# A change to a kernel

A Trainium2 kernel in raw Bass. Each change is traced through the code before it is run; then its result is given, and at the end why.

## The inputs

From the reference program:

~~~python
kernel_name = 'mk_conv_attn_hybrid_d2_conv_nchw512_r2_a7524b'
~~~

The reference program's inputs, by name, type and shape:

~~~text
x: float32 [2, 256, 32, 32]
L0_conv_norm_w: float32 [256]
L0_conv_norm_b: float32 [256]
L0_conv_wq: float32 [256, 256]
L0_conv_bq: float32 [256]
L0_conv_wk: float32 [256, 256]
L0_conv_bk: float32 [256]
L0_conv_wv: float32 [256, 256]
L0_conv_bv: float32 [256]
L0_conv_wp: float32 [256, 256]
L0_conv_bp: float32 [256]
L1_attn_Wq: float32 [256, 256]
L1_attn_bq: float32 [256]
L1_attn_Wk: float32 [256, 256]
L1_attn_bk: float32 [256]
L1_attn_Wv: float32 [256, 256]
L1_attn_bv: float32 [256]
L1_attn_Wo: float32 [256, 256]
L1_attn_bo: float32 [256]
L1_ffn_Wg: float32 [256, 8]
L1_ffn_bg: float32 [8]
L1_ffn_W1: float32 [8, 256, 384]
L1_ffn_b1: float32 [8, 384]
L1_ffn_W2: float32 [8, 384, 256]
L1_ffn_b2: float32 [8, 256]
~~~

## The kernel

This version passes the check below. Parts that the changes do not touch are left out, as marked.

~~~python
from contextlib import ExitStack
import numpy as np
import concourse.bass as bass
from concourse import mybir
ALU = mybir.AluOpType
ACT = mybir.ActivationFunctionType
AX_X = mybir.AxisListType.X
F32 = mybir.dt.float32
F16 = mybir.dt.float16
U32 = mybir.dt.uint32
P = 128
B = 2
C = 256
CC = C // P
N = 1024
NT = N // P
HALF = N // 2
QUARTER = N // 4
HEADS = 8
# ... lines 20 to 25 left out
T = B * N
TT = T // P
TILES = 2 * TT + E - 1
# ... lines 29 to 32 left out
ODD, EVEN = 4 * HALF, 2 * QUARTER
# ... lines 34 to 37 left out
def dft_constants():
# ... lines 39 to 49 left out
    o0, io0 = rows(1 + 2 * k, HALF, False)
    o1, io1 = rows(1 + 2 * (k + P), HALF, False)
    e, ie = rows(2 + 4 * k, QUARTER, False)
    z, iz = rows(4 * k, QUARTER, True)
    def forward(parts, length):
        m = np.concatenate(parts, 0).T
# ... lines 56 to 58 left out
    fwd = np.concatenate([forward(o0 + o1, HALF), forward(e, QUARTER), forward(z, QUARTER)], 1)
# ... lines 60 to 70 left out
    route[:, TILES:2 * TILES] = 3 * T + P * tile[None, :] + p[:, None]
# ... lines 72 to 81 left out
def conv_attn_moe_kernel(nc, g, out, debug=None):
    with ExitStack() as ctx:
        def sb(name, shape, dt=F32):
            return ctx.enter_context(nc.sbuf_tensor(name, shape, dt))
        def sem(name):
            return ctx.enter_context(nc.semaphore(name))
# ... lines 88 to 95 left out
        ps = ctx.enter_context(nc.psum_tensor("ps", [P, 8, 512], F32))
        psS = ps[:, 0:2, :].rearrange("p a n -> p (a n)")
        psV = ps[:, 2:6, :].rearrange("p a n -> p (a n)").rearrange("p (j c) -> p j c", c=C)
# ... lines 99 to 102 left out
        ident, blockdiag = const[:, 0:P], const[:, P:2 * P]
# ... lines 104 to 134 left out
        x_sb = [view(l0, 24 * b, [CC, N], F32) for b in range(B)]
        h = [[view(l0, 24 * b + 8 + 4 * i, [CC, N], F16) for i in range(2)] for b in range(B)]
        z = [[view(l0, 24 * b + 16 + 4 * i, [CC, N], F16) for i in range(2)] for b in range(B)]
        bn = sb("bn", [P, B * CC, 2, 6])
        mv = sb("mv", [P, B * CC, 2])
        gn = sb("gn", [P, 8, B * CC])
# ... lines 141 to 147 left out
        sm = sb("sm", [P, 5, B * NT])
        t1 = sb("t1", [P, B, NT, C])
# ... lines 150 to 163 left out
        val = [sb(f"val{b}", [P, NT, C]) for b in range(B)]
# ... lines 165 to 198 left out
        for n in range(B * NT):
# ... lines 200 to 210 left out
        def bank(f):
            return ps[:, bank_of(f), :]
# ... lines 213 to 216 left out
        filled, v_taken, a_taken, high_made = sem("filled"), sem("v_taken"), sem("a_taken"), sem("high_made")
        sums_full, sums_taken = sem("sums_full"), sem("sums_taken")
# ... lines 219 to 222 left out
        s_full, s_exp = sem("s_full"), sem("s_exp")
        x_in = [sem(f"x_in{q}") for q in range(B * CC)]
        w_in, aw_in, small_in, late_in, const_in, fwd_in = sem("w_in"), sem("aw_in"), sem("small_in"), sem("late_in"), sem("const_in"), sem("fwd_in")
        inv32_in, inv_in = sem("inv32_in"), sem("inv_in")
        rows_ready, mean_ready, spread_ready, affine_ready = sem("rows_ready"), sem("mean_ready"), sem("spread_ready"), sem("affine_ready")
        h32_ready, h0_low, h1_high, h1_low = sem("h32_ready"), sem("h0_low"), sem("h1_high"), sem("h1_low")
        bias_ready, p_high, p_low, u_ready = sem("bias_ready"), sem("p_high"), sem("p_low"), sem("u_ready")
        var_ready, rstd_ready, xf32_ready, xf_high, xf_ready = (sem(n) for n in ("var_ready", "rstd_ready", "xf32_ready", "xf_high", "xf_ready"))
        spec_ready, peak_ready, exp_ready, weight_ready = (sem(n) for n in ("spec_ready", "peak_ready", "exp_ready", "weight_ready"))
        y_ready, y_high, y_low = sem("y_ready"), sem("y_high"), sem("y_low")
        cx_high, cx_low0, cx_low1 = sem("cx_high"), sem("cx_low0"), sem("cx_low1")
        shift_ready = sem("shift_ready")
        yn_ready, t_bo = sem("yn_ready"), sem("t_bo")
        crossed, wh_ready, vi_weighed = sem("crossed"), sem("wh_ready"), sem("vi_weighed")
        v_step = sem("v_step")
        root_ready = sem("root_ready")
        out_sem = sem("out_sem")
        consts_made = sem("consts_made")
        ACTV = nc.scalar.activation
        V, PL, PE = nc.vector, nc.gpsimd, nc.tensor
        xrows = nc.dram_tensor("token_rows_dram", (T, 2 * C), F16).ap()
        yrows = nc.dram_tensor("expert_rows_dram", (2 * T + TILES * P, C), F32).ap()
        late_consts = uT[:, :, :].rearrange("p a c -> p (a c)")
        small_a, small_b = (u[i][:, :, :].rearrange("p a c -> p (a c)").bitcast(F32) for i in range(2))
        const16 = late_consts[:, 0:2 * P + TT].bitcast(F16)
        ident16, before, all_ones, iota128 = (const16[:, k * P:(k + 1) * P] for k in range(4))
        token_id = const16[:, 4 * P:]
        route_f32 = late_consts[:, 2 * P + TT:2 * P + TT + 2 * TILES + TT + E * TT]
        iota_tile, spare_row = route_f32[:, 0:TILES], route_f32[:, TILES:2 * TILES]
        thresholds, scan_mask = route_f32[:, 2 * TILES:2 * TILES + TT], route_f32[:, 2 * TILES + TT:]
        wg_sb = sb("wg_sb", [P, CC, E])
        mean_of_all = sb("mean_of_all", [P, P])
        b1_sb = sb("b1_sb", [P, E, HC])
        b2_all = qk[:, :, C:2 * C]
        stage = [view(prep, 3 * i, [CC * H], F32) for i in range(2)]
        experts = view(l0, 0, [E, 4 * CC * H], F16)
        yn16 = [val[b][:, :, :].rearrange("p a c -> p (a c)").bitcast(F16).rearrange("p (a c) -> p a c", a=NT) for b in range(B)]
        tT = [view(l0, 0, [CC, N], F32), view(work, 8, [CC, N], F32)]
        sc, mx = (small_a[:, k * P:(k + 1) * P].rearrange("p (j e) -> p j e", e=E) for k in range(2))
        gidx = small_b[:, 0:P].bitcast(U32).rearrange("p (j e) -> p j e", e=E)
        gt = small_b[:, P:P + 4 * TT].rearrange("p (k j) -> p k j", k=4)
        cum = small_b[:, P + 4 * TT:P + 4 * TT + 4 * E].rearrange("p (k e) -> p k e", k=4)
        rt = view(work, 0, [6, TT * E], F32)
        oh = view(work, 3, [3, TT * E], F16)
        oh32 = view(work, 4, [2, TT * E], F32)
        slot = view(work, 5, [3, 2 * TT], F32)
        slot_u = view(work, 5.5, [3, 2 * TT], F32).bitcast(U32)
        onehot_p = view(tiles, 8, [2 * TT, P], F16)
        onehot_t = view(tiles, 0, [2 * TT, 2 * TILES], F16)
        pf = view(work, 6, [5, TILES], F32)
        idx = sb("idx", [P, 2, TILES], U32)
        wcmp = view(work, 7, [TILES * E + TILES + TILES], F16)
        gx = view(late, 0, [6, 2 * C], F16)
# ... lines 276 to 281 stand in the diff
        psy = [ps[:, 4, 0:C], ps[:, 5, 0:C]]
        ygot = view(l0, 0, [2, TT, C], F32)
        outT = view(l0, 32, [B * CC, N], F32)
        tt = t1[:, :, :, :].rearrange("p b j c -> p (b j) c")
        ffn_in, b1_in, b2_in = sem("ffn_in"), sem("b1_in"), sem("b2_in")
        stage_in = [sem("stage_in0"), sem("stage_in1")]
        we_high, we_low = sem("we_high"), sem("we_low")
        row_high, row_low, row_out = sem("row_high"), sem("row_low"), sem("row_out")
# ... lines 290 to 303 stand in the diff
            for b in range(B):
                for k in range(CC):
                    sp.dma_start(x_sb[b][:, k, :], g["x"][b].rearrange("(k p) a b -> k p (a b)", p=P)[k]).then_inc(x_in[b * CC + k], 16)
                if b == 0:
                    sp.dma_start(const[:, :], g["const_f32"]).then_inc(const_in, 16)
                    for n, name in enumerate(["L0_conv_norm_w", "L0_conv_norm_b", "L0_conv_bq", "L0_conv_bk", "L0_conv_bv"]):
                        sp.dma_start(cols[:, n, :], g[name].rearrange("(k p) -> p k", p=P), allow_slow_non_contiguous=True).then_inc(small_in, 16)
            for i, name in enumerate(["fwd_hi", "fwd_lo"]):
                sp.dma_start(fwd[i][:, :], g[name]).then_inc(fwd_in, 16)
            for i, name in enumerate(["inv_hi", "inv_lo"]):
                sp.dma_start(inv[i][:, :], g[name]).then_inc(inv_in, 16)
            sp.wait_ge(sums_full, B * NT)
            sp.dma_start(inv32, g["inv_f32"]).then_inc(inv32_in, 16)
            sp.dma_start(wg_sb[:, :, :], g["L1_ffn_Wg"].rearrange("(k p) e -> p k e", p=P)).then_inc(ffn_in, 16)
            for e in range(E):
                sp.dma_start(b1_sb[:, E - 1 - e, :], g["L1_ffn_b1"][e].rearrange("(k p) -> p k", p=P), allow_slow_non_contiguous=True).then_inc(b1_in, 16)
            def stage_load(n):
                if n == 0:
                    sp.wait_ge(filled, FIRST[f"U{B * NT - 1}"] + 1)
                if n >= 2:
                    sp.wait_ge(we_low, n - 1)
                w = g["L1_ffn_W2" if n % 2 else "L1_ffn_W1"][n // 2].rearrange("(k p) h -> p k h", p=P)
                sp.dma_start(stage[n % 2].rearrange("p (k h) -> p k h", k=HC if n % 2 else CC), w).then_inc(stage_in[n % 2], 16)
            for n in range(2):
                stage_load(n)
            sp.wait_ge(sums_full, B * NT)
            sp.wait_ge(u_ready, B * NT)
            sp.dma_start(const16, g["const_f16"]).then_inc(ffn_in, 16)
            sp.dma_start(route_f32, g["route_f32"]).then_inc(ffn_in, 16)
            for n in range(2, 8):
                stage_load(n)
            sp.wait_ge(spec_ready, B)
            for e in range(E):
                sp.dma_start(b2_all[:, E - 1 - e, :], g["L1_ffn_b2"][e].partition_broadcast(P)).then_inc(b2_in, 16)
            for b in range(B):
                for n in range(8, 14) if b == 0 else range(14, 16):
                    stage_load(n)
                sp.wait_ge(row_low, b + 1)
                sp.dma_start(xrows[b * N:(b + 1) * N, :].rearrange("(j p) c -> p j c", p=P), yn16[b]).then_inc(row_out, 16)
            for k in range(4):
                sp.wait_ge(scattered[k], 16 * len(range(k, TILES, 4)))
# ... lines 345 to 357 stand in the diff
            PL.memset(mean_of_all[:, :], 1.0 / C).then_inc(consts_made, 1)
            pool.dma_start(bp_all[:, :], g["L0_conv_bp"].partition_broadcast(P)).then_inc(late_in, 16)
            pool.dma_start(bo_all[:, :], g["L1_attn_bo"].partition_broadcast(P)).then_inc(late_in, 16)
            pool.dma_start(bg_all[:, :], g["L1_ffn_bg"].partition_broadcast(P)).then_inc(late_in, 16)
            for n, name in enumerate(["bq", "bk", "bv"]):
                pool.dma_start(qkv_row[:, n * C:(n + 1) * C], g[f"L1_attn_{name}"].rearrange("(a n) -> a n", a=1)).then_inc(late_in, 16)
            pool.wait_ge(consts_made, 2)
            def group_root(b):
                wait_taken(pool, fills(f"gn{b}")[1])
                PL.tensor_tensor(gn[:, 3, b * CC:(b + 1) * CC], gn[:, 5, b * CC:(b + 1) * CC], half_neg[:, 0:CC], ALU.pow).then_inc(root_ready, 1)
            group_root(0)
            def rstd(n):
                pool.wait_ge(var_ready, n + 1)
                PL.tensor_tensor(trs[:, 1, :], trs[:, 0, :], half_neg[:, :], ALU.pow).then_inc(rstd_ready, 1)
            for n in range(B * NT):
                if n in (4, 5):
                    k = n - 4
                    pool.wait_ge(h1_high, k + 1)
                    PL.tensor_tensor(h[1][1][:, k, :], h32[:, k, :], h[1][0][:, k, :], ALU.subtract).then_inc(h1_low, 1)
                pool.wait_ge(p_high, n + 1)
                if n >= 2:
                    pool.wait_ge(sums_full, n - 1)
                PL.tensor_tensor(Pt[1][:, n % 2, :], prob[:, n % 2, :], Pt[0][:, n % 2, :], ALU.subtract).then_inc(p_low, 1)
                if n == 1:
                    group_root(1)
                if n == 8:
                    rstd(0)
            def expert_low(n):
                pool.wait_ge(we_high, n + 1)
                o = (n % 2) * 2 * CC * H
                PL.tensor_tensor(experts[:, E - 1 - n // 2, o + CC * H:o + 2 * CC * H], stage[n % 2],
                                 experts[:, E - 1 - n // 2, o:o + CC * H], ALU.subtract).then_inc(we_low, 1)
            def rows_low(b):
                pool.wait_ge(row_high, b + 1)
                PL.tensor_tensor(yn16[b][:, :, C:2 * C], yn, yn16[b][:, :, 0:C], ALU.subtract).then_inc(row_low, 1)
            def cross_products(b):
                wait_taken(pool, fills(f"Q{b}")[-1])
                for n, (qi, ki) in enumerate([(1, 0), (0, 1)]):
# ... lines 396 to 438 left out
            pool.wait_ge(row_out, 16 * B)
            pool.wait_ge(idx_ready, 1)
            for i in range(TILES + 7):
# ... lines 442 to 448 left out
                if s >= 0:
                    pool.wait_ge(y_taken, s + 1)
                    pool.indirect_dma_start(yrows, bass.IndirectOffsetOnAxis(idx[:, 1, s:s + 1], 0), ysb[:, s % 4, :], None).then_inc(scattered[s % 4], 16)
            for n, q in enumerate(POOL_PAIRS):
                pool.wait_ge(weighed, n + 1)
                js = slice(2 * q, 2 * q + 2)
                PL.tensor_tensor(ygot[:, 0, js, :], ygot[:, 0, js, :], ygot[:, 1, js, :], ALU.add).then_inc(pool_added, 1)
                pool.wait_ge(pool_added, n + 1)
                PL.tensor_tensor(tt[:, js, :], tt[:, js, :], ygot[:, 0, js, :], ALU.add).then_inc(pool_combined, 1)
        @block.scalar
        def _(act):
# ... lines 460 to 465 left out
            def make_high(f, dst, src, **kw):
                act.wait_ge(filled, f + 1)
                ACTV(dst, src, ACT.Identity, **kw).then_inc(high_made, 1)
            def take(f, dst, src, **kw):
                act.wait_ge(filled, f + 1)
                ACTV(dst, src, ACT.Identity, **kw).then_inc(a_taken, 1)
# ... lines 472 to 475 left out
            def normalise(b):
# ... lines 477 to 479 left out
                for k in range(CC):
                    q = b * CC + k
                    ACTV(h32[:, k, :], x_sb[b][:, k, :], ACT.Identity, bias=gn[:, 7, q:q + 1],
                         scale=gn[:, 6, q:q + 1]).then_inc(h32_ready, 1)
            def z_high(b, m):
                wait_taken(act, FIRST["small"])
                for half in range(2):
                    f = FIRST[f"G{b}_{m}"] + half
                    make_high(f, z[b][0][:, m, half * 512:(half + 1) * 512], bank(f), bias=gq[:, m:m + 1])
# ... lines 489 to 492 left out
            def xf_hi(b):
                for i, part in enumerate((slice(0, 4), slice(4, 8))):
                    act.wait_ge(xf32_ready, 2 * b + i + 1)
                    ACTV(xf[0][:, part, :], xf32[b][:, part, :], ACT.Identity).then_inc(xf_high, 1)
# ... lines 497 to 503 left out
            def delays(b):
                act.wait_ge(peak_ready, b + 1)
                ACTV(dspace[b][2][0:HEADS, :], dspace[b][0][0:HEADS, :], ACT.Exp, bias=top[:, 16:17], scale=1.0 / (N * DK)).then_inc(exp_ready, 1)
            def y_hi(b):
                for i in range(2):
                    act.wait_ge(y_ready, 2 * b + i + 1)
                    ACTV(Y[0][:, i::2, :], Y32[:, i::2, :], ACT.Identity).then_inc(y_high, 1)
            def cx_hi(b):
                for m in range(CC):
                    wait_taken(act, FIRST[f"I{b}"] + 2 * m + 1)
                    ACTV(cx[0][:, m, :], cx32[:, m, :], ACT.Identity).then_inc(cx_high, 1)
            def expert_high(n):
                act.wait_ge(stage_in[n % 2], 16 * (n // 2 + 1))
                if n == 0:
                    act.wait_ge(sums_full, B * NT)
# ... lines 519 to 525 left out
                ACTV(experts[:, E - 1 - n // 2, o:o + CC * H], stage[n % 2], ACT.Identity).then_inc(we_high, 1)
            def rows_high(b):
# ... lines 528 to 530 left out
                for j in range(NT):
                    last = ACTV(yn[:, j, :], t1[:, b, j, :], ACT.Identity, bias=trs[:, 2, j:j + 1], scale=trs[:, 1, j:j + 1])
                last.then_inc(yn_ready, 1)
                act.wait_ge(yn_ready, b + 1)
                ACTV(yn16[b][:, :, 0:C], yn, ACT.Identity).then_inc(row_high, 1)
# ... lines 536 to 546 left out
            for n in range(B * NT):
# ... lines 548 to 554 left out
                ACTV(prob[:, n % 2, :], psS, ACT.Exp, bias=sm[:, 2, n:n + 1], accum_out=sm[:, 3, n:n + 1]).then_inc(s_exp, 1)
# ... lines 556 to 558 left out
                ACTV(Pt[0][:, n % 2, :], prob[:, n % 2, :], ACT.Identity).then_inc(p_high, 1)
                if n == 2:
                    normalise(1)
                if n in (3, 4):
                    act.wait_ge(h32_ready, CC + n - 2)
                    ACTV(h[1][0][:, n - 3, :], h32[:, n - 3, :], ACT.Identity).then_inc(h1_high, 1)
# ... lines 565 to 576 left out
            delays(0)
            take_qkv(1, range(6))
            y_hi(0)
            take_qkv(1, range(6, NT))
            for n in range(4):
                expert_high(n)
            cx_hi(0)
            delays(1)
            for n in range(4, 8):
                expert_high(n)
            turned_tokens(0)
            y_hi(1)
            for n in range(8, 12):
                expert_high(n)
            cx_hi(1)
            rows_high(0)
            turned_tokens(1, range(1))
            for n in range(12, 14):
                expert_high(n)
            turned_tokens(1, range(1, 4))
            rows_high(1)
            for n in range(14, 2 * E):
                expert_high(n)
            act.wait_ge(gate_ready, 1)
            ACTV(gt[:, 1, :], gt[:, 0, :], ACT.Exp).then_inc(gexp_ready, 1)
            act.wait_ge(b1_in, 16 * E)
            act.wait_ge(where_ready, 1)
            for s in range(TILES):
                e = act.value_load(where[0:1, s:s + 1], min_val=0, max_val=E - 1)
                act.wait_ge(hid_full, s + 1)
                if s >= 3:
                    act.wait_ge(hid_low, s - 2)
                for m in range(HC):
                    last = ACTV(hf[:, s % 3, m * P:(m + 1) * P], psh[s % 2][:, m * P:(m + 1) * P], ACT.Gelu,
                                bias=b1_sb[:, bass.ds(e, 1), m])
                last.then_inc(gelu_done, 1)
                act.wait_ge(gelu_done, s + 1)
                if s >= 3:
# ... lines 615 to 622 stand in the diff
            act.wait_ge(gates_ready, 1)
            weigh(POOL_PAIRS[0])
            for n, q in enumerate(TURN_ORDER):
# ... lines 626 to 633 stand in the diff
            def step(ins):
                steps[0] += 1
                ins.then_inc(v_step, 1)
                dve.wait_ge(v_step, steps[0])
            def full(f):
                dve.wait_ge(filled, f + 1)
            def low(f, dst, src, hi, scalar=1.0, op0=ALU.mult):
                full(f)
                dve.wait_ge(high_made, high_count(f))
                V.scalar_tensor_tensor(out=dst, in0=src, scalar=scalar, in1=hi, op0=op0, op1=ALU.subtract).then_inc(v_taken, 1)
            V.memset(ones[:, :], 1.0)
            step(V.memset(dc_row[:, :], 0.0))
            V.memset(dc_row[:, 0:1], float(N)).then_inc(rows_ready, 1)
            def channel_stats(b):
                for q in range(b * CC, (b + 1) * CC):
                    dve.wait_ge(x_in[q], 16)
                    for s in range(2):
                        last = V.bn_stats(bn[:, q, s, :], x_sb[b][:, q % CC, s * 512:(s + 1) * 512])
                    step(last)
                    last = V.bn_aggr(mv[:, q, :], bn[:, q, :, :].rearrange("p a b -> p (a b)"))
                last.then_inc(mean_ready, 1)
            def group_mean(b):
                q = slice(b * CC, (b + 1) * CC)
                f = fills(f"gn{b}")[0]
                full(f)
                V.tensor_copy(gn[:, 1, q], bank(f)[:, 0:CC]).then_inc(v_taken, 1)
                wait_taken(dve, f)
                step(V.tensor_tensor(gn[:, 2, q], mv[:, q, 0], gn[:, 1, q], ALU.subtract))
                step(V.tensor_tensor(gn[:, 4, q], gn[:, 2, q], gn[:, 2, q], ALU.mult))
                V.tensor_tensor(gn[:, 4, q], gn[:, 4, q], mv[:, q, 1], ALU.add).then_inc(spread_ready, 1)
            def group_affine(b):
                q = slice(b * CC, (b + 1) * CC)
                f = fills(f"gn{b}")[1]
                full(f)
                V.tensor_scalar(gn[:, 5, q], bank(f)[:, 0:CC], EPS_CONV, None, ALU.add).then_inc(v_taken, 1)
                dve.wait_ge(small_in, 16 * 5)
                dve.wait_ge(root_ready, b + 1)
                step(V.tensor_tensor(gn[:, 6, q], gn[:, 3, q], cols[:, NW, :], ALU.mult))
# ... lines 672 to 700 left out
            def z_low(b, m):
                for half in range(2):
                    f = FIRST[f"G{b}_{m}"] + half
                    s = slice(half * 512, (half + 1) * 512)
# ... lines 705 to 740 left out
            def token_shift(b):
                dve.wait_ge(rstd_ready, B + b + 1)
# ... lines 743 to 751 left out
            def xf_low(b):
                for i, part in enumerate((slice(0, 4), slice(4, 8))):
                    dve.wait_ge(xf_high, 2 * b + i + 1)
                    V.tensor_tensor(xf[1][:, part, :], xf32[b][:, part, :], xf[0][:, part, :], ALU.subtract).then_inc(xf_ready, 1)
            def x_low(b, m):
                for k in range(2):
                    f = FIRST[f"D{b}_{m}"] + k
                    s = slice(k * 512, (k + 1) * 512)
# ... lines 760 to 777 left out
            def delays(b):
                hs = slice(0, HEADS)
# ... lines 780 to 788 left out
                V.tensor_tensor(corr[:, 0:HALF], ep.rearrange("p a b -> p (a b)"), bank(fo)[hs, :], ALU.add)
                V.tensor_tensor(corr[:, HALF:N], ep.rearrange("p a b -> p (a b)"), bank(fo)[hs, :], ALU.subtract).then_inc(v_taken, 1)
# ... lines 791 to 799 left out
                V.tensor_scalar(by_sum[:, :], ident[hs, hs], top[:, 18:19], None, ALU.mult).then_inc(weight_ready, 1)
            def w_fold(b):
                f = FIRST[f"T{b}"]
# ... lines 803 to 813 left out
            def apply_delays(b):
# ... lines 815 to 818 left out
                pairs = wh_raw[:, :].rearrange("p (a i h) -> p a i h", i=2, h=HEADS)
                m = pair_mask.rearrange("p (a h) -> p a h", h=HEADS)
                w = [wh[:, n, :].rearrange("p (a h) -> p a h", h=HEADS) for n in range(4)]
                V.tensor_tensor(w[2], m, pairs[:, :, 0, :], ALU.mult)
                step(V.tensor_tensor(w[0], m, pairs[:, :, 1, :], ALU.mult))
                step(V.tensor_tensor(w[1], pairs[:, :, 1, :], w[0], ALU.subtract))
# ... lines 825 to 833 left out
                V.tensor_tensor(pr[0], vr, wide(pairs[:, :, 0, :]), ALU.mult)
# ... lines 835 to 842 left out
            def inverse(b):
                for m in range(CC):
# ... lines 845 to 849 left out
                    V.tensor_tensor(ehalf[b][:, m, QUARTER:HALF], e0, bank(fe)[:, 0:QUARTER], ALU.add)
                    V.tensor_tensor(ehalf[b][:, m, HALF:HALF + QUARTER], e0, bank(fe)[:, 0:QUARTER], ALU.subtract).then_inc(v_taken, 1)
                    wait_taken(dve, fe)
                    full(fo)
                    ee = ehalf[b][:, m, QUARTER:HALF + QUARTER]
                    V.tensor_tensor(cx32[:, m, 0:HALF], ee, bank(fo), ALU.add)
                    V.tensor_tensor(cx32[:, m, HALF:N], ee, bank(fo), ALU.subtract).then_inc(v_taken, 1)
# ... lines 857 to 866 left out
            def gate_take(b):
                for half, f in enumerate(fills(f"gate{b}")):
                    full(f)
                    js = slice(b * NT + half * NT // 2, b * NT + (half + 1) * NT // 2)
                    V.tensor_tensor(sc[:, js, :], bank(f)[:, 0:NT // 2 * E].rearrange("p (j e) -> p j e", e=E),
                                    trs[:, 1, half * NT // 2:(half + 1) * NT // 2].unsqueeze(2).to_broadcast([P, NT // 2, E]), ALU.mult).then_inc(v_taken, 1)
                    wait_taken(dve, f)
            def gate_order(b):
                js = slice(b * NT, (b + 1) * NT)
# ... lines 876 to 886 left out
            def route():
# ... lines 888 to 925 left out
                step(V.tensor_tensor(after, iota_tile[0:1, :].unsqueeze(2).to_broadcast([1, TILES, E]),
                                     cum[0:1, 1, :].unsqueeze(1).to_broadcast([1, TILES, E]), ALU.is_ge))
                step(V.tensor_reduce(pf[0:1, 0, :], after, AX_X, ALU.add))
                step(V.tensor_scalar(pf[0:1, 1, :], pf[0:1, 0, :], -1.0, float(E - 1), ALU.mult, ALU.add))
                step(V.tensor_scalar(pf[0:1, 2, :], pf[0:1, 1, :], 0.0, None, ALU.max))
                V.tensor_copy(where[:, 0:TILES], pf[0:1, 2, :]).then_inc(where_ready, 1)
                dve.wait_ge(gexp_ready, 1)
                step(V.tensor_scalar(gt[:, 3, :], gt[:, 1, :], 1.0, None, ALU.add))
                step(V.reciprocal(gt[:, 2, :], gt[:, 3, :]))
                V.tensor_tensor(gt[:, 3, :], gt[:, 1, :], gt[:, 2, :], ALU.mult).then_inc(gates_ready, 1)
                dve.wait_ge(gates_ready, 1)
                f = FIRST["perm"]
                full(f)
                V.tensor_copy(pf[:, 0, :], bank(f)[:, 0:TILES])
                step(V.tensor_copy(pf[:, 1, :], bank(f)[:, TILES:2 * TILES]))
                V.tensor_copy(idx[:, 0, :], pf[:, 0, :]).then_inc(idx_ready, 1)
                V.tensor_scalar(pf[:, 2, :], pf[:, 1, :], 0.0, None, ALU.is_equal)
                step(V.scalar_tensor_tensor(out=pf[:, 3, :], in0=pf[:, 1, :], scalar=float(T), in1=pf[:, 0, :], op0=ALU.mult, op1=ALU.add))
                step(V.tensor_tensor(pf[:, 4, :], pf[:, 2, :], spare_row, ALU.mult))
                step(V.scalar_tensor_tensor(out=pf[:, 2, :], in0=pf[:, 3, :], scalar=float(T), in1=pf[:, 4, :], op0=ALU.subtract, op1=ALU.add))
                V.tensor_copy(idx[:, 1, :], pf[:, 2, :]).then_inc(idx_ready, 1)
            def take_gathered(s):
                dve.wait_ge(x_turned, s + 1)
                if s >= 2:
                    dve.wait_ge(hid_full, s - 1)
                V.tensor_copy(xT[:, s % 2, :], psx[s % 2]).then_inc(x_taken, 1)
            def hidden_low(s):
                dve.wait_ge(hid_high, s + 1)
                if s >= 3:
                    dve.wait_ge(y_full, s - 2)
                V.tensor_tensor(hh[1][:, s % 3, :], hf[:, s % 3, :], hh[0][:, s % 3, :], ALU.subtract).then_inc(hid_low, 1)
            def take_result(s):
                e = dve.value_load(where[0:1, s:s + 1], min_val=0, max_val=E - 1)
                dve.wait_ge(y_full, s + 1)
                if s >= 4:
                    dve.wait_ge(scattered[s % 4], 16 * (s // 4))
                V.tensor_tensor(ysb[:, s % 4, :], psy[s % 2], b2_all[:, bass.ds(e, 1), :].rearrange("p a c -> p (a c)"), ALU.add).then_inc(y_taken, 1)
            def combine():
# ... lines 964 to 977 stand in the diff
            low(f, UW[1][:, :, 0:C], bank(f).rearrange("p (k c) -> p k c", k=CC), UW[0][:, :, 0:C])
            for n in range(B * NT + 1):
                if n >= 1:
                    weigh_values(n - 1)
                if n < B * NT:
                    score_max(n)
                if n == 0:
                    channel_stats(1)
                if n == 1:
                    group_mean(1)
                if n == 2:
                    group_affine(1)
                if 1 <= n <= 4:
                    attn_weight_low(n - 1)
                if n in (6, 7):
                    z_low(1, n - 6)
                if n == NT:
                    dve.wait_ge(late_in, 16 * 6)
                    take_tokens(0)
                if n == 9:
                    token_stats(0)
                if n == 10:
                    token_norm(0)
                if n == 11:
                    fold_tokens(0)
                if n == 12:
                    xf_low(0)
                if n in (14, 15):
                    x_low(0, n - 14)
            take_tokens(1)
            token_stats(1)
            token_norm(1)
            fold_tokens(1)
            xf_low(1)
            cross_spectrum(0)
            x_low(1, 0)
            x_low(1, 1)
# ... lines 1015 to 1048 left out
        def _(pe):
            at = [0]
            def fill(name):
# ... lines 1052 to 1063 left out
                elif f < PHASE2 + 4:
                    pe.wait_ge(s_exp, B * NT)
                elif f < PHASE2 + 8:
                    pe.wait_ge(sums_taken, (NT // 2) * B)
# ... lines 1068 to 1070 left out
            def product(dst, parts, more=()):
# ... lines 1072 to 1075 left out
                for n, (lhs, rhs) in enumerate(seq):
                    last = PE.matmul(dst, lhs, rhs, start=(n == 0), stop=(n == len(seq) - 1))
# ... lines 1078 to 1080 left out
            S = slice(None)
            def group_means(b):
                pe.wait_ge(mean_ready, b + 1)
                PE.matmul(fill(f"gn{b}")[:, 0:CC], blockdiag, mv[:, b * CC:(b + 1) * CC, 0], start=True, stop=True).then_inc(filled, 1)
            def group_spreads(b):
                pe.wait_ge(spread_ready, b + 1)
                PE.matmul(fill(f"gn{b}")[:, 0:CC], blockdiag, gn[:, 4, b * CC:(b + 1) * CC], start=True, stop=True).then_inc(filled, 1)
            def attn_weight(w):
# ... lines 1089 to 1091 left out
                for m in range(CC):
                    for o in range(CC):
                        last = PE.transpose(dst[:, m * C + o * P:m * C + (o + 1) * P], raw(4 + w, o)[:, m * P:(m + 1) * P], ident)
# ... lines 1095 to 1099 left out
            for m in range(CC):
                for o in range(CC):
                    last = PE.transpose(dst[:, m * C + o * P:m * C + (o + 1) * P], raw(WP, o)[:, m * P:(m + 1) * P], ident)
# ... lines 1103 to 1105 left out
            for m in range(CC):
                for o in range(CC):
                    last = PE.matmul(dst[:, m * C:(m + 1) * C], raw(WQ, o)[:, m * P:(m + 1) * P], raw(WK, o), start=(o == 0), stop=(o == CC - 1))
# ... lines 1109 to 1112 left out
            for col, w, c in ((0, WK, BQ), (2, WQ, BK)):
                for m in range(CC):
                    for o in range(CC):
                        PE.matmul(dst[:, col + m:col + m + 1], raw(w, o)[:, m * P:(m + 1) * P], cols[:, c, o:o + 1], start=(o == 0), stop=(o == CC - 1))
            for o in range(CC):
                PE.matmul(dst[0:1, 4:5], cols[:, BQ, o:o + 1], cols[:, BK, o:o + 1], start=(o == 0), stop=(o == CC - 1))
            for o in range(CC):
                last = PE.matmul(dst[0:1, 8:8 + C], cols[:, BV, o:o + 1], wpT[:, o, :], start=(o == 0), stop=(o == CC - 1))
            last.then_inc(filled, 1)
            def project_queries(b, m):
# ... lines 1123 to 1125 left out
                for half in range(2):
                    s = slice(half * 512, (half + 1) * 512)
                    product(fill(f"G{b}_{m}"), [(hl(A, S, k, slice(m * P, (m + 1) * P)), hl(h[b], S, k, s)) for k in range(CC)]).then_inc(filled, 1)
            def project_values(n):
# ... lines 1130 to 1133 left out
                product(fill(f"U{n}")[:, 0:C + 1], [(hl(h[b], S, k, slice(i * P, (i + 1) * P)), hl(UW, S, k, S)) for k in range(CC)],
                        [(ones[:, :], t[:, :]) for t in ub]).then_inc(filled, 1)
            def scores(n):
# ... lines 1137 to 1141 left out
                for half in range(2):
                    last = product(psS[:, half * 512:(half + 1) * 512],
                                   [(hl(z[b], S, k, slice(i * P, (i + 1) * P)), hl(h[b], S, k, slice(half * 512, (half + 1) * 512))) for k in range(CC)])
                last.then_inc(s_full, 1)
            def sum_values(n):
                b, i = n // NT, n % NT
                if i == 0:
# ... lines 1149 to 1152 left out
                    for j in range(NT):
                        for k in range(CC):
                            PE.matmul(psV[:, j, k * P:(k + 1) * P], x_sb[b][:, k, j * P:(j + 1) * P], ident, is_transpose=True,
# ... lines 1156 to 1158 left out
                for j in range(NT):
                    for l, r in ((0, 0), (0, 1), (1, 0)):
                        last = PE.matmul(psV[:, j, :], Pt[l][:, n % 2, j * P:(j + 1) * P], u[r][:, n % 2, :],
                                         start=False, stop=(i == NT - 1), skip_group_check=True)
                last.then_inc(sums_full, 1)
            def spectra(b, m):
                pe.wait_ge(fwd_in, 32)
                pe.wait_ge(xf_ready, 2 * b + 1)
                cs_ = slice(m * P, (m + 1) * P)
# ... lines 1168 to 1174 left out
            def project(b, chunks=range(NT)):
                pe.wait_ge(late_in, 16 * 6)
                wait_taken(pe, FIRST[f"D{b}_1"] + 1)
                for j in chunks:
                    for lo, n in ((0, 512), (512, 256)):
                        more = [(dc_row[:, :], qkv_row[:, lo:lo + n])] if j == 6 else []
                        product(fill(f"Q{b}")[:, 0:n], [(hl(xhat, S, k, slice(j * P, (j + 1) * P)), hl(qkvW, S, k, slice(lo, lo + n))) for k in range(CC)],
                                more).then_inc(filled, 1)
            def correlate(b):
# ... lines 1184 to 1188 left out
                for which in range(2):
                    for k in range(2):
                        last = PE.matmul(dst[0:HEADS, which * QUARTER:(which + 1) * QUARTER], sp_(4 + 2 * which + k),
# ... lines 1192 to 1194 left out
                for k in range(4):
                    last = PE.matmul(dst[0:HEADS, :], sp_(k), odd(inv32, k), start=(k == 0), stop=(k == 3))
                last.then_inc(filled, 1)
            def weight_spectrum(b):
                pe.wait_ge(weight_ready, b + 1)
                dst = fill(f"T{b}")
                for j in range(NT):
                    last = PE.matmul(dst[:, j * HEADS:(j + 1) * HEADS], dspace[b][1][0:HEADS, j * P:(j + 1) * P], by_sum[:, :], start=True, stop=True)
                last.then_inc(filled, 1)
                wait_taken(pe, FIRST[f"T{b}"])
                dst = fill(f"W{b}")
                for j in range(NT):
                    if j < 4:
                        ks = [(k, tuple(odd(t, k)[:, j * P:(j + 1) * P] for t in fwd)) for k in range(4)]
                    else:
                        which = (j - 4) // 2
                        ks = [(4 + 2 * which + k, tuple(even(t, which, k)[:, (j % 2) * P:(j % 2 + 1) * P] for t in fwd)) for k in range(2)]
                    last = product(dst[:, j * HEADS:(j + 1) * HEADS],
                                   [(tab, hl(wT, S, slice(k * HEADS, (k + 1) * HEADS))) for k, tab in ks])
                last.then_inc(filled, 1)
            def inverse(b):
                pe.wait_ge(inv_in, 32)
                pe.wait_ge(y_low, 2 * b + 2)
                for m in range(CC):
                    cs_ = slice(m * P, (m + 1) * P)
# ... lines 1220 to 1225 left out
            def out_project(b, chunks=range(NT)):
                pe.wait_ge(cx_low0, b + 1)
                pe.wait_ge(cx_low1, b + 1)
                for j in chunks:
                    product(fill(f"O{b}")[:, 0:C], [(hl(cx, S, k, slice(j * P, (j + 1) * P)), hl(woW, S, k, S)) for k in range(CC)]).then_inc(filled, 1)
            def turn_tokens(b, k):
                wait_taken(pe, fills(f"O{b}")[2 * k + 1])
                dst = fill(f"YT{b}")
                for m in range(CC):
                    for a in range(2):
                        last = PE.transpose(dst[:, m * 2 * P + a * P:m * 2 * P + (a + 1) * P], t1[:, b, 2 * k + a, m * P:(m + 1) * P], ident)
                last.then_inc(filled, 1)
            def gate(b, half):
                wait_taken(pe, FIRST["wgm"])
                wait_taken(pe, fills(f"YT{b}")[2 * half + 1])
                dst = fill(f"gate{b}")
                for j in range(NT // 2):
                    at_token = (half * NT // 2 + j) * P
                    for k in range(CC):
                        last = PE.matmul(dst[:, j * E:(j + 1) * E], tT[b][:, k, at_token:at_token + P], wg_sb[:, k, :],
                                         start=(k == 0), stop=(k == CC - 1))
                last.then_inc(filled, 1)
            def turn_gathered(s):
# ... lines 1249 to 1251 left out
                for k in range(4):
                    last = PE.matmul(psx[s % 2][:, k * P:(k + 1) * P], gx[:, s % 6, k * P:(k + 1) * P], ident16, start=True, stop=True)
                last.then_inc(x_turned, 1)
            def hidden(s):
# ... lines 1256 to 1259 left out
                for m in range(HC):
                    for n, (l, r, k) in enumerate([(l, r, k) for k in range(CC) for l, r in ((0, 0), (0, 1), (1, 0))]):
                        o = l * CC * H + k * H + m * P
                        last = PE.matmul(psh[s % 2][:, m * P:(m + 1) * P], experts[:, bass.ds(e, 1), o:o + P].rearrange("p a c -> p (a c)"),
# ... lines 1264 to 1267 left out
            def results(s):
# ... lines 1269 to 1272 left out
                for n, (l, r, m) in enumerate([(l, r, m) for m in range(HC) for l, r in ((0, 0), (0, 1), (1, 0))]):
                    o = (2 + r) * CC * H + m * C
                    last = PE.matmul(psy[s % 2], hh[l][:, s % 3, m * P:(m + 1) * P], experts[:, bass.ds(e, 1), o:o + C].rearrange("p a c -> p (a c)"),
# ... lines 1276 to 1280 left out
            def read_where(i):
                n = min(8, TILES - i)
                _, at_expert[i % 16:i % 16 + n] = nc.values_load_multi_w_load_instructions(
                    where[0:1, i:i + n], engines=(mybir.EngineType.PE,), min_val=0, max_val=E - 1,
# ... lines 1285 to 1288 left out
            for m in range(CC):
                for o in range(CC):
                    last = PE.matmul(dst[:, m * C:(m + 1) * C], raw(WV, o)[:, m * P:(m + 1) * P], wpT[:, o, :], start=(o == 0), stop=(o == CC - 1))
            last.then_inc(filled, 1)
            for n in range(B * NT):
# ... lines 1294 to 1307 left out
            sum_values(B * NT - 1)
# ... lines 1309 to 1316 left out
            for k in range(CC):
                last = PE.matmul(dst[:, 0:E], mean_of_all[:, :], wg_sb[:, k, :], start=(k == 0), stop=(k == CC - 1))
# ... lines 1319 to 1333 left out
            for k in range(1, 4):
                turn_tokens(1, k)
            gate(1, 0)
            gate(1, 1)
            pe.wait_ge(choice_ready, 1)
            dst = fill("rank")
            PE.matmul(dst[:, 0:TT * E], before, oh[:, 2, :], start=True, stop=True)
            PE.matmul(dst[:, TT * E:2 * TT * E], all_ones, oh[:, 2, :], start=True, stop=True).then_inc(filled, 1)
            dst = fill("perm")
            for q in range(2 * TT):
                if q == 0:
                    pe.wait_ge(hot_weighed, 2)
                if q % 8 == 0:
                    pe.wait_ge(perm_part, q // 8 + 1)
                last = PE.matmul(dst[:, 0:2 * TILES], onehot_p[:, q, :], onehot_t[:, q, :], start=(q == 0), stop=(q == 2 * TT - 1))
            last.then_inc(filled, 1)
            pe.wait_ge(idx_ready, 1)
            pe.wait_ge(where_ready, 1)
            pe.wait_ge(we_low, 2 * E)
            read_where(0)
            for i in range(TILES + 3):
                if i < TILES:
                    turn_gathered(i)
                first = hidden(i - 1) if 0 <= i - 1 < TILES else iter(())
                second = results(i - 3) if 0 <= i - 3 < TILES else iter(())
                for n in range(3 * HC):
                    next(first, None)
                    next(second, None)
                    next(first, None)
                    if n == 4 and 0 < i < TILES and i % 8 == 0:
                        read_where(i)
                for _ in first:
                    pass
                for _ in second:
                    pass
            for n, q in enumerate(TURN_ORDER):
                if q in POOL_PAIRS:
# ... lines 1371 to 1381 stand in the diff
        'L1_attn_bk', 'L1_attn_Wv', 'L1_attn_bv', 'L1_attn_Wo', 'L1_attn_bo', 'L1_ffn_Wg', 'L1_ffn_bg',
        'L1_ffn_W1', 'L1_ffn_b1', 'L1_ffn_W2', 'L1_ffn_b2']
def kernel(**inputs):
    import numpy as _np
    import concourse.bacc as _bacc
    from concourse import mybir as _mybir
    from concourse.bass_utils import run_bass_kernel_spmd as _run
    nc = _bacc.Bacc("TRN2", target_bir_lowering=False, num_devices=1)
    arrays, tensors = {}, {}
    given = {name: _np.ascontiguousarray(inputs[name]) for name in _INS}
    for name, a in {**given, **dft_constants()}.items():
        arrays[f"in_{name}_dram"] = a
        tensors[name] = nc.dram_tensor(f"in_{name}_dram", a.shape, _mybir.dt.from_np(a.dtype), kind="ExternalInput").ap()
    out = nc.dram_tensor("out_0_dram", (B, C, 32, 32), _mybir.dt.float32, kind="ExternalOutput").ap()
    conv_attn_moe_kernel(nc, tensors, out)
    r = _run(nc, [arrays], core_ids=[0])
    return r.results[0]["out_0_dram"]
~~~

## The check

Each version is built for the chip and then run in the instruction-level simulator with its race detector on. The run must end, and the outputs must be finite and agree with the reference within bounds. A version can fail by a data race, a semaphore race, a deadlock, NaN or inf, wrong values, a read of memory that it has not written, or a refusal by the build. The simulator fills memory that was never written with NaN and refuses most reads of bytes that still belong to an earlier tile.

## Change 1, to the kernel above

~~~diff
--- before.py
+++ after.py
@@ -276,6 +276,10 @@
         hf = view(late, 6, [3, HC * P], F32)
         hh = [view(late, 10.5 + 2.25 * i, [3, HC * P], F16) for i in range(2)]
         xT = view(late, 15, [2, 4 * P], F16)
+        def out_part(q):
+            return outT[:, (q // 4) * CC:(q // 4 + 1) * CC, (q % 4) * 2 * P:(q % 4 + 1) * 2 * P]
+        def out_bank(n):
+            return ps[:, n, :].rearrange("p (k t) -> p k t", k=CC)
         ysb = view(late, 17, [4, C], F32)
         psx = [ps[:, 0, :], ps[:, 1, :]]
         psh = [ps[:, 2, 0:HC * P], ps[:, 3, 0:HC * P]]
@@ -290,14 +294,15 @@
         gate_ready, gexp_ready, choice_ready, perm_part, idx_ready, where_ready = (
             sem(n) for n in ("gate_ready", "gexp_ready", "choice_ready", "perm_part", "idx_ready", "where_ready"))
         gates_ready, weighed, pool_added, pool_combined = sem("gates_ready"), sem("weighed"), sem("pool_added"), sem("pool_combined")
+        OUT_PAIRS = ((0, 1), (2, 3), (4, 5), (6,), (7,))
         POOL_PAIRS, TURN_ORDER = (1, 4), (0, 2, 1, 3, 5, 4, 6, 7)
         hot_ready, hot_weighed = sem("hot_ready"), sem("hot_weighed")
         gathered = [sem(f"gathered{k}") for k in range(6)]
         scattered = [sem(f"scattered{k}") for k in range(4)]
         x_turned, x_taken, hid_full, gelu_done, hid_high, hid_low, y_full, y_taken = (
             sem(n) for n in ("x_turned", "x_taken", "hid_full", "gelu_done", "hid_high", "hid_low", "y_full", "y_taken"))
-        y_in = [sem(f"y_in{k}") for k in range(8)]
-        combined, out_turned, out_taken = sem("combined"), sem("out_turned"), sem("out_taken")
+        y_in = [[sem(f"y{c + 1}_in{q}") for q in range(8)] for c in range(2)]
+        combined, out_turned, out_taken, last_taken = sem("combined"), sem("out_turned"), sem("out_taken"), sem("last_taken")
         block = ctx.enter_context(nc.Block())
         @block.sync
         def _(sp):
@@ -345,13 +350,14 @@
             for q in range(8):
                 for c in range(2):
                     sp.dma_start(ygot[:, c, 2 * q:2 * q + 2, :],
-                                 yrows[c * T + 2 * q * P:c * T + 2 * (q + 1) * P, :].rearrange("(j p) c -> p j c", p=P)).then_inc(y_in[q], 16)
-            for b in range(B):
-                for half in range(2):
-                    sp.wait_ge(out_taken, 1 + max(TURN_ORDER.index(4 * b + 2 * half + i) for i in range(2)))
-                    sp.dma_start(out[b].rearrange("(k p) a b -> p k (a b)", p=P)[:, :, half * HALF:(half + 1) * HALF],
-                                 outT[:, b * CC:(b + 1) * CC, half * HALF:(half + 1) * HALF]).then_inc(out_sem, 16)
-            sp.wait_ge(out_sem, 16 * 2 * B)
+                                 yrows[c * T + 2 * q * P:c * T + 2 * (q + 1) * P, :].rearrange("(j p) c -> p j c", p=P)).then_inc(y_in[c][q], 16)
+            for pairs in OUT_PAIRS:
+                b, of = pairs[0] // 4, slice(pairs[0] % 4 * 2 * P, (pairs[-1] % 4 + 1) * 2 * P)
+                sp.wait_ge(out_taken, 1 + max(TURN_ORDER.index(q) for q in pairs))
+                if TURN_ORDER[-1] in pairs:
+                    sp.wait_ge(last_taken, 1)
+                sp.dma_start(out[b].rearrange("(k p) a b -> p k (a b)", p=P)[:, :, of], outT[:, b * CC:(b + 1) * CC, of]).then_inc(out_sem, 16)
+            sp.wait_ge(out_sem, 16 * len(OUT_PAIRS))
         @block.gpsimd
         def _(pool):
             PL.memset(half_neg[:, :], -0.5).then_inc(consts_made, 1)
@@ -615,8 +621,8 @@
                     act.wait_ge(y_full, s - 2)
                 ACTV(hh[0][:, s % 3, :], hf[:, s % 3, :], ACT.Identity).then_inc(hid_high, 1)
             def weigh(q):
-                act.wait_ge(y_in[q], 32)
                 for c in range(2):
+                    act.wait_ge(y_in[c][q], 16)
                     for j in (2 * q, 2 * q + 1):
                         last = ACTV(ygot[:, c, j, :], ygot[:, c, j, :], ACT.Identity, scale=gt[:, 2 + c, j:j + 1])
                 last.then_inc(weighed, 1)
@@ -626,8 +632,8 @@
                 if n == 3:
                     weigh(POOL_PAIRS[1])
                 act.wait_ge(out_turned, n + 1)
-                ACTV(outT[:, (q // 4) * CC:(q // 4 + 1) * CC, (q % 4) * 2 * P:(q % 4 + 1) * 2 * P],
-                     ps[:, 6 + n % 2, :].rearrange("p (k t) -> p k t", k=CC), ACT.Identity).then_inc(out_taken, 1)
+                ks = slice(0, 1 if n == 7 else CC)
+                ACTV(out_part(q)[:, ks, :], out_bank(n)[:, ks, :], ACT.Identity).then_inc(out_taken, 1)
         @block.vector
         def _(dve):
             steps = [0]
@@ -964,14 +970,16 @@
                 for q in range(8):
                     if q in POOL_PAIRS:
                         continue
-                    dve.wait_ge(y_in[q], 32)
                     for c in range(2):
+                        dve.wait_ge(y_in[c][q], 16)
                         for j in (2 * q, 2 * q + 1):
                             last = V.scalar_tensor_tensor(out=tt[:, j, :], in0=ygot[:, c, j, :], scalar=gt[:, 2 + c, j:j + 1],
                                                           in1=tt[:, j, :], op0=ALU.mult, op1=ALU.add)
                         if c == 0:
                             step(last)
                     last.then_inc(combined, 1)
+                dve.wait_ge(out_turned, 8)
+                V.tensor_copy(out_part(TURN_ORDER[-1])[:, 1, :], out_bank(7)[:, 1, :]).then_inc(last_taken, 1)
             z_low(0, 0)
             z_low(0, 1)
             f = FIRST["UW"]
@@ -1371,11 +1379,9 @@
                     pe.wait_ge(pool_combined, POOL_PAIRS.index(q) + 1)
                 else:
                     pe.wait_ge(combined, q + 1 - sum(p < q for p in POOL_PAIRS))
-                if n >= 2:
-                    pe.wait_ge(out_taken, n - 1)
                 for a in range(2):
                     for m in range(CC):
-                        last = PE.transpose(ps[:, 6 + n % 2, m * 2 * P + a * P:m * 2 * P + (a + 1) * P], tt[:, 2 * q + a, m * P:(m + 1) * P], ident)
+                        last = PE.transpose(ps[:, n, m * 2 * P + a * P:m * 2 * P + (a + 1) * P], tt[:, 2 * q + a, m * P:(m + 1) * P], ident)
                 last.then_inc(out_turned, 1)
 _INS = ['x', 'L0_conv_norm_w', 'L0_conv_norm_b', 'L0_conv_wq', 'L0_conv_bq', 'L0_conv_wk', 'L0_conv_bk',
         'L0_conv_wv', 'L0_conv_bv', 'L0_conv_wp', 'L0_conv_bp', 'L1_attn_Wq', 'L1_attn_bq', 'L1_attn_Wk',
~~~

### Trace

**Step 1. The hunks in order.**
- H1: helpers `out_part(q)` (slice of `outT`) and `out_bank(n)` (PSUM bank n viewed as [P, CC, 256]).
- H2: `OUT_PAIRS`; `y_in` grows from 8 to 16 semaphores; new semaphore `last_taken`.
- H3 (sync): each `ygot` load increments `y_in[c][q]`; five output stores replace four; waits on `out_taken`, `last_taken`, `out_sem`.
- H4 (scalar `weigh`): a wait on `y_in[c][q]` at 16 per c replaces one wait at 32.
- H5 (scalar): evacuation reads bank n instead of 6 + n % 2; at n = 7 only k = 0.
- H6 (vector `combine`): the same per-c waits; a new `tensor_copy` from bank 7, k = 1.
- H7 (tensor): the wait on `out_taken` is removed; transposes write bank n, 0 to 7.

**Step 2. H1, shapes.** `outT` is [P, 4, 1024] and CC = 2. `out_part(7)` is rows 2:4, columns 768:1024, shape [P, 2, 256]. `out_bank(n)` splits 512 fp32 into 2 × 256. The expressions match the old inline ones, and the shapes agree.

**Step 3. H2, semaphore count.** Nine semaphores are added. The printed lines name roughly a hundred, and the Trainium skill's architecture overview gives 256 per NeuronCore. Lines 219 to 222 are left out, so no exact total can be formed.

**Step 4. H3, H4 and the H6 waits on `y_in`.** Each `y_in[c][q]` has one DMA adding 16 and is waited at 16. Scalar waits for q = 1 and 4, vector for q = 0, 2, 3, 5, 6, 7. Each read of `ygot[:, c, j, :]` follows the wait for that c and q. GpSimd reads both halves after `weighed`, attached to the last activation of c = 1, which follows both waits. Only the full count of one DMA can meet each wait.

**Step 5. H3, the stores.** `TURN_ORDER` = (0, 2, 1, 3, 5, 4, 6, 7), so turn indices are q0→0, q2→1, q1→2, q3→3, q5→4, q4→5, q6→6, q7→7.
- (0,1): b = 0, columns 0:512, `out_taken` ≥ 3.
- (2,3): b = 0, columns 512:1024, ≥ 4.
- (4,5): b = 1, columns 0:512, ≥ 6.
- (6,): b = 1, columns 512:768, ≥ 7.
- (7,): b = 1, columns 768:1024, ≥ 8, and `last_taken` ≥ 1.

All columns of both batches are covered once. Scalar alone increments `out_taken`, eight times. `out_sem` ends at 5 × 16 = 80, the value waited for.

**Step 6. H7, reuse of banks 0 to 5.** With one bank per turn, no transpose overwrites a bank that an earlier turn filled, so the removed `out_taken` wait guards nothing among the eight turns. The question is whether the expert loop's readers of banks 0 to 5 have finished: `psx` (banks 0, 1, read by vector `take_gathered`), `psh` (banks 2, 3, read by the scalar Gelu), `psy` (banks 4, 5, read by vector `take_result`).

Turn 0 waits `pe.wait_ge(combined, 1)`. That increment follows `dve.wait_ge(y_in[c][0], 16)`. Those loads are issued after `sp.wait_ge(scattered[k], 16 * len(range(k, TILES, 4)))` for all four k. With T = 2048 and TT = 16, TILES = 32 + E − 1; the 16 staged loads and `range(14, 2 * E)` give E = 8, so TILES = 39, and the waits are 160, 160, 160, 144. Every scatter s follows `pool.wait_ge(y_taken, s + 1)`, so `take_result(38)` has completed its read of `psy`.

`take_result(s)` waits on `y_full`, so `results(38)` is done. It consumes `hh`, made after `act.wait_ge(gelu_done, s + 1)` and `dve.wait_ge(hid_high, s + 1)`. The waits inside `results` and `hidden` (lines 1269 to 1272, 1256 to 1259) are left out. The printed chain closes banks 4 and 5 in full. Banks 0 to 3 close through those data dependencies, whose tensor-side waits are not printed.

**Step 7. H5, scalar reads for n = 0 to 6.** At n = 0, `act.wait_ge(out_turned, 1)` precedes the read of bank 0, while tensor may be writing bank 1. At n = 3 the read is of bank 3 after `out_turned` ≥ 4. At n = 6 it is bank 6 after ≥ 7, while tensor writes bank 7. `out_turned` is attached to the last transpose of each turn, and the Trainium skill's page "TensorE: Matmul & The Clock Gate" states that matmuls start and end in program order. Reader and writer are always in different banks, and each read has its wait.

**Step 8. H5 with H6, the last turn.** At n = 7, q = 7. Scalar runs `act.wait_ge(out_turned, 8)` and then `ACTV(out_part(q)[:, ks, :], out_bank(n)[:, ks, :], ...)` with `ks = slice(0, 1)`: bank 7, columns 0:256, all 128 partitions. Vector runs `dve.wait_ge(out_turned, 8)` and then `V.tensor_copy(out_part(TURN_ORDER[-1])[:, 1, :], out_bank(7)[:, 1, :])`: bank 7, columns 256:512, all 128 partitions.

Both operands are legal: vector reads one fp32 PSUM input and writes fp32 SBUF, and the destinations are `outT` rows 2 and 3, which are disjoint. The transposes of turn 7 wrote all 512 columns.

Does anything order the two reads against each other? The vector copy waits only on `out_turned`; no wait on `out_taken` ≥ 8 precedes it. The scalar activation waits only on `out_turned`; `last_taken` is waited on by sync alone. The preceding vector instruction is the last `scalar_tensor_tensor` for q = 7, whose `combined` increment (the sixth) releases turn 7 and carries no scalar dependency. The same increment of `out_turned` releases both engines.

The Trainium skill's page "PSUM — Partial Sum Buffer" states that two different engines on one bank and quadrant collide, a scalar read against a vector read included, even at disjoint columns, and that guarding must go by bank and quadrant rather than address. Both reads span all four quadrants of bank 7. This is an unordered PSUM bank conflict, present in the dependency structure on every schedule.

**Step 9. Deadlock.** Vector waits for `out_turned` ≥ 8 after issuing all six `combined` increments. Tensor needs `combined` 1, 2, then `pool_combined` 1, `combined` 3, 4, `pool_combined` 2, `combined` 5, 6. Scalar issues `weigh(4)` at n = 3, after `out_turned` ≥ 3, which needs only `weigh(1)`. No printed wait closes a cycle; the place where `combine()` is called is left out.

**Step 10. Weighing.** Shapes, coverage, semaphore counts and bank reuse hold on the printed lines, with the bank 0 to 3 chain resting partly on unprinted waits. The one certain fault is step 8: scalar and vector read bank 7 with no order between them. The check counts a PSUM bank conflict as a data race, so the forecast is a failure of that kind at the last turn, the remaining doubt being whether a read against a read is flagged.

Verdict before the run: it fails with a data race (chance of passing: 22 in 100).

### Result

The version failed with a data race.

~~~text
PsumBankConflict: PSUM bank conflict (core 0): Activation READ(ps) and the earlier DVE READ(ps) both use PSUM bank 7, partitions 0-31, and nothing orders them: the earlier instruction is DVE instruction #643 and engine Activation is only synchronized with DVE instructions through #642.
Prior Instruction I-4310 : DVE TensorCopy wait:S[out_turned]>=8 out=[dt.float32@l0_set+12032:[[12288, 128], [1, 256]]] in=[dt.float32@ps_set+3840:[[4096, 128], [1, 256]]]  update:S[last_taken]++1
Current Instruction I-2373 : ACT Activation wait:S[out_turned]>=8 out=[dt.float32@l0_set+11008:[[12288, 128], [1, 256]]] in=[dt.float32@ps_set+3584:[[4096, 128], [1, 256]], 0, 1, 0] func=ActivationFunctionType.Identity  update:S[out_taken]++1
~~~

## Trying a fix

Step 8 found it. DVE's `tensor_copy` reads `ps` offset 3840, ACT's activation 3584: both bank 7, both released by `out_turned` 8. A repair needs separate banks to keep the split parallel; bank 0 serves once `out_taken` reaches 1.

~~~diff
--- before.py
+++ after.py
@@ -980,5 +980,5 @@
                     last.then_inc(combined, 1)
                 dve.wait_ge(out_turned, 8)
-                V.tensor_copy(out_part(TURN_ORDER[-1])[:, 1, :], out_bank(7)[:, 1, :]).then_inc(last_taken, 1)
+                V.tensor_copy(out_part(TURN_ORDER[-1])[:, 1, :], out_bank(0)[:, 1, :]).then_inc(last_taken, 1)
             z_low(0, 0)
             z_low(0, 1)
@@ -1380,7 +1380,9 @@
                 else:
                     pe.wait_ge(combined, q + 1 - sum(p < q for p in POOL_PAIRS))
+                if n == 7:
+                    pe.wait_ge(out_taken, 1)
                 for a in range(2):
                     for m in range(CC):
-                        last = PE.transpose(ps[:, n, m * 2 * P + a * P:m * 2 * P + (a + 1) * P], tt[:, 2 * q + a, m * P:(m + 1) * P], ident)
+                        last = PE.transpose(ps[:, 0 if n == 7 and m == 1 else n, m * 2 * P + a * P:m * 2 * P + (a + 1) * P], tt[:, 2 * q + a, m * P:(m + 1) * P], ident)
                 last.then_inc(out_turned, 1)
 _INS = ['x', 'L0_conv_norm_w', 'L0_conv_norm_b', 'L0_conv_wq', 'L0_conv_bq', 'L0_conv_wk', 'L0_conv_bk',
~~~

Scalar alone reads bank 7 and vector reads bank 0. Tensor rewrites bank 0 only after scalar's first take, and `out_turned` 8 carries that order to vector. The new wait closes no cycle, since that take needs only turn 0. The column offsets stay the same, so values should hold. The remaining risk is a second conflict in bank 0, which turn 7 now rewrites. Chance of passing: 90 in 100.

The patched version passed the check.

The pass confirms that the last turn's two reads no longer conflict and that no other fault showed in the check; the patched version was not run on a chip. The patch cures the fault and keeps the split between scalar and vector. Separate banks were not the only way to keep the split parallel: giving the two engines different 32-partition quadrants of bank 7 would also have done so. `pe.wait_ge(out_taken, 1)` also stands ahead of the m = 0 transposes into bank 7, which do not need it.

## Why change 1 failed

The rule comes from the Trainium skill's page "PSUM — Partial Sum Buffer": two engines may not touch one bank and quadrant at once, read against read and disjoint columns included. In the starting kernel scalar alone evacuated the eight output turns. That page reports `PSUM_COLLISION` and mostly wrong data for colliding readers on trn2, so a chip would be expected to raise that error, and could return wrong data, when the reads overlap (not run).

The trace in hindsight. Step 8 decided it, and it holds. The result settles the doubt of step 10: a read against a read is flagged. It also shows that the build accepted the nine added semaphores, whose total step 3 could not form. Step 6 rested on left-out waits in `results` and `hidden` for banks 0 to 3, and step 9 on the unprinted call of `combine()`; the pass of the patched version, which keeps the reuse of banks 0 to 5 and that call, shows no conflict and no deadlock there.

To carry over. When the evacuation of one PSUM result is split between ScalarE and VectorE, check that the two parts lie in different banks or quadrants, or that a semaphore orders one read after the other; disjoint columns and a shared wait on the producer do not suffice.
